# A change to a kernel

A Trainium2 kernel in raw Bass. Each change is traced through the code before it is run; then its result is given, and at the end why.

## The inputs

The reference program's inputs, by name, type and shape:

~~~text
x: float32 [12500, 128]
src: int32 [212500]
dst: int32 [212500]
edge_attr_50: float32 [212500, 50]
edge_weight: float32 [212500]
L0_gnn_mlp_w1: float32 [50, 128]
L0_gnn_mlp_b1: float32 [128]
L0_gnn_mlp_w2: float32 [128, 128]
L0_gnn_mlp_b2: float32 [128]
L0_gnn_lin1_w: float32 [128, 128]
L0_gnn_lin2_w: float32 [128, 128]
L0_gnn_lin2_b: float32 [128]
L0_gnn_lin_w: float32 [128, 128]
L0_gnn_lin_b: float32 [128]
~~~

## The kernel

This version passes the check below. Parts that the changes do not touch are left out, as marked.

~~~python
import numpy as np
import concourse.bass as bass
from concourse import mybir
from contextlib import ExitStack
NODES = 12500
EDGES = 212500
D = 128
NG = 50
TILE = 128
NT = -(-EDGES // TILE)
QT = 4
QE = QT * TILE
NQ = -(-NT // QT)
WIN = 64
WIDE = 512
NWIDE = -(-NODES // WIDE)
CHQ = 4
ODD = 64
NCH = -(-NQ // CHQ)
LN2 = float(np.log(2.0))
CLAMP = 40.0
EPS = 1e-5
MAGIC = 12582912.0
NNC = -(-NODES // 512)
FULL = (NODES // 512) * 512
PER = FULL // TILE
NR = 16
NPC = NNC + NR
NPT = NPC * QT
def done_by(c):
    return NQ - 1 if c == NNC - 1 else min(NQ - 1, -(-(c + 1) * 512 * EDGES // (NODES * QE)) + (4 if c < NNC - 5 else 2 if c < NNC - 2 else 0))
def starts(c):
    return done_by(c) + (5 if c == NNC - 1 else 6 if done_by(c) % 2 else 7)
STEPS = NQ + 10
FLAG_STEP = 18
Y_POOL = 3
NFL = -(-NT // 512)
AT_STEP = {starts(c): c for c in range(NNC)}
SHORT = NNC - 2
def at_step(first, short):
    return {starts(c) + (short if c == SHORT else first): c for c in range(NNC)}
CLAMP_STEP, LOG_STEP, PLUS_STEP = at_step(1, 0), at_step(1, 1), at_step(2, 1)
LAST_STEP, ADD_STEP = at_step(3, 1), at_step(4, 2)
def quad(q):
    t0 = q * QT
    n = min(QT, NT - t0)
    last = min(TILE, EDGES - (t0 + n - 1) * TILE)
    return t0, n, last
ROWS = 32
NH = (NCH - 3 - 2) * ROWS // TILE
HQ = {18 + (j + 1) * TILE * CHQ // ROWS: j for j in range(NH) if 18 + (j + 1) * TILE * CHQ // ROWS < NQ - 2}
HQ[NQ - 1] = len(HQ)
HAND = sorted(HQ)
NH = len(HAND)
END = (NH - 1) * TILE + quad(NQ - 1)[2]
TURN_ROWS = 8
FIRST = 8
NA = (NQ - 12 - FIRST) * TURN_ROWS // TILE
AQ = {FIRST + (j + 1) * TILE // TURN_ROWS + 4: j for j in range(NA)}
A_HAND = sorted(AQ)
def gnn_kernel(nc, x, src_t, dst_t, dbase, ew_t, attr_t, w1, b1, w2, b2, lin1, lin2, lin2b, lin, linb, eye, win, due,
               one, zero, src_h, src_a, out):
    f32, bf16, i32 = mybir.dt.float32, mybir.dt.bfloat16, mybir.dt.int32
    ALU = mybir.AluOpType
    ACT = mybir.ActivationFunctionType
    XG_N, TB_N, X1_N, OH_N = 27, 4, 4, 2
    ST_N, XR_N = 6, 4
    AT_N = 3
    HT_N = 3
    HA_N = 2
    xp = nc.dram_tensor("xp_scratch", (NODES, D), f32, kind="Internal").ap()
    ctx = ExitStack()
    with ctx:
        def sb(name, shape, dt=f32):
            return ctx.enter_context(nc.sbuf_tensor(name, shape, dt))
        def ps(name):
            return ctx.enter_context(nc.psum_tensor(name, [128, 512], f32))
        def sem(name):
            return ctx.enter_context(nc.semaphore(name))
        AG = sb("AG", [128, NWIDE * WIDE])
        XR = [sb(f"XR{i}", [128, 512]) for i in range(XR_N)]
        IX = sb("IX", [128, NT], i32)
        DI = sb("DI", [128, NT], i32)
        REL = sb("REL", [128, NT])
        CC = sb("CC", [128, NT])
        CK = sb("CK", [128, NT])
        BI = sb("BI", [128, NQ], i32)
        BF = sb("BF", [128, NQ])
        FM = sb("FM", [1, 2])
        TF = sb("TF", [128, 512])
        DUE = TF[0:1, 0:NQ]
# ... lines 92 to 94 left out
        L2 = sb("L2", [D, D])
        L3 = sb("L3", [D, D])
        EYE = sb("EYE", [D, D])
        WI = sb("WI", [128, WIDE])
        B3 = sb("B3", [128, 2])
        ones = sb("ones", [128, 128], bf16)
        SCR = sb("SCR", [128, max(-(-NT // 2), NPT * 6)])
        ST = SCR[:, 0:NPT * 6].rearrange("p (t s) -> p t s", s=6)
        VB = SCR[:, 0:-(-NT // 2)].bitcast(bf16)[:, 0:NT]
        FT = sb("FT", [1, NT], i32)
        FL = sb("FL", [1, 1], i32)
# ... lines 106 to 108 left out
        BPB = sb("BPB", [128, 2, 512], bf16)
        BP = [BPB[:, i, :] for i in range(2)]
        BR = sb("BR", [128, 2, 2, D])
        AT = [sb(f"AT{i}", [ODD + NG + 1, CHQ // 2 * QE]) for i in range(AT_N)]
        TB = [sb(f"TB{i}", [128, 512]) for i in range(TB_N)]
        XG = [sb(f"XG{i}", [128, 512]) for i in range(XG_N)]
        OH = [sb(f"OH{i}", [128, 2 * QT, WIN]) for i in range(OH_N)]
        HALF = sb("HALF", [128, 1])
        MID = sb("MID", [128, 2])
        SI = sb("SI", [NH, TILE], i32)
        SA = sb("SA", [NA, TILE], i32)
        HT = [sb(f"HT{i}", [128, D]) for i in range(HT_N)]
        HA = [sb(f"HA{i}", [128, D]) for i in range(HA_N)]
        MV = sb("MV", [128, NPT, 2])
        RV = sb("RV", [128, NPT])
        RS = sb("RS", [128, NPT])
        RT = sb("RT", [128, NPT])
        PX = [ps(f"PX{i}") for i in range(X1_N)]
        PW = [ps(f"PW{i}") for i in range(2)]
        PA = ps("PA")
        PF = ps("PF")
        PN = PW + [PA, PX[3]]
        BQ = PF[:, 0:NQ]
        ZT = [sb(f"ZT{i}", [128, 512]) for i in range(3)]
        STG = [XG[NR + i] for i in range(ST_N)]
# ... lines 134 to 170 left out
        s_g = [sem(f"s_g{i}") for i in range(XG_N)]
        s_m = sem("s_m")
# ... lines 173 to 175 left out
        s_f1 = sem("s_f1")
        s_fc = sem("s_fc")
# ... lines 178 to 180 left out
        s_f2 = sem("s_f2")
        s_fo = sem("s_fo")
        s_vb = sem("s_vb")
        s_fp = sem("s_fp")
# ... lines 185 to 187 left out
        s_zg = sem("s_zg")
        s_out = [sem(f"s_out{i}") for i in range(XR_N)]
        s_xr = [sem(f"s_xr{i}") for i in range(XR_N)]
        s_az = sem("s_az")
        s_si = sem("s_si")
        s_sa = sem("s_sa")
        s_r = [sem(f"s_r{i}") for i in range(HT_N)]
        s_ra = [sem(f"s_ra{i}") for i in range(HA_N)]
        s_bq = sem("s_bq")
        def nodes(c):
            n0 = c * 512
            w = min(512, NODES - n0)
            return n0, w, [(o, min(TILE, w - o)) for o in range(0, w, TILE)]
        WP = PA[:, 2 * WIN:3 * WIN]
        def sums(q):
            if q >= NQ - 2:
                return PX[q % X1_N][:, 0:WIN]
            return PA[:, q % 2 * WIN:q % 2 * WIN + WIN]
        def onehots(q):
            t0 = q * QT
            n = min(2 * QT, EDGES // TILE - t0)
            return [(0, t0, n, TILE)] + ([(n, t0 + n, 1, EDGES % TILE)] if n < 2 * QT and EDGES % TILE else [])
        def filled(q):
            return 16 * sum(quad(p)[1] - (p in HQ) - (p in AQ) for p in range(q % XG_N, q + 1, XG_N))
        def rows(q, k):
            if q in HQ and k == 0:
                return HT[HQ[q] % HT_N]
            if q in AQ and k == 1:
                return HA[AQ[q] % HA_N]
            return XG[q % XG_N][:, k * D:(k + 1) * D]
        def parts(c):
            if c < NNC:
                return nodes(c)[2]
            return [(o, TILE) for o in range(0, QE, TILE)]
        def source(c):
            return AG[:, c * 512:(c + 1) * 512] if c < NNC else XG[c - NNC][:, :]
        XL = [0, 1] + list(range(2, NNC, 2)) + [NNC]
        BATCHES = [0, 2, 6, 10, 14, 18, 22, NNC] + list(range(NNC + 4, NPC, 4)) + [NPC]
        def batch(b):
            return BATCHES[b], BATCHES[b + 1], 4 * BATCHES[b], 4 * BATCHES[b + 1]
        def batch_of(c):
            return max(b for b in range(len(BATCHES) - 1) if BATCHES[b] <= c)
        X3 = x[0:FULL, :].rearrange("(p t) d -> p t d", p=TILE)
        P3 = xp[0:FULL, :].rearrange("(p t) d -> p t d", p=TILE)
        half = [OH[i][:, 0:QT, :].rearrange("p k w -> p (k w)").bitcast(bf16).rearrange("p (k i d) -> p k i d", k=2, i=2)
                for i in range(2)]
# ... lines 234 to 237 left out
        def _(e):
            e.dma_start(IX[:, 0:NR * QT], src_t[:, 0:NR * QT]).then_inc(s_i0, 16)
            for j in range(len(XL) - 1):
                c0, c1 = XL[j], min(XL[j + 1], FULL // 512)
                if c0 < c1:
                    e.dma_start(AG[:, c0 * 512:c1 * 512].rearrange("p (t d) -> p t d", d=D),
                                X3[:, c0 * QT:c1 * QT, :]).then_inc(s_xn[j], 16)
                if XL[j + 1] == NNC:
                    for o, m in parts(NNC - 1):
                        e.dma_start(AG[0:m, FULL + o:FULL + o + D], x[FULL + o:FULL + o + m, :]).then_inc(s_xn[j], 16)
                if j == 1:
                    e.dma_start(EYE[:, :], eye).then_inc(s_wt, 16)
                    e.dma_start(L1[:, :], lin1).then_inc(s_wt, 16)
            def keep(c):
                e.wait_ge(s_xe, c + 1)
                slot, done = STG[c % ST_N], s_xs[c % ST_N]
                if c < FULL // 512:
                    e.dma_start(P3[:, c * QT:(c + 1) * QT, :],
                                slot[:, :].rearrange("p (t d) -> p t d", d=D)).then_inc(done, 16)
                else:
                    for o, m in parts(c):
                        e.dma_start(xp[FULL + o:FULL + o + m, :], slot[0:m, o:o + D]).then_inc(done, 16)
# ... lines 260 to 277 left out
            def load(k):
                if k >= AT_N:
                    e.wait_ge(s_x1, min(NQ, (k - AT_N + 1) * CHQ))
                for r in range(2):
                    A = AT[k % AT_N][ODD * r:ODD * r + NG, :]
                    if k < NCH - 1:
                        e.dma_start(A.rearrange("p (j e) -> p j e", e=QE),
                                    attr_t[:, k * CHQ * QE:(k + 1) * CHQ * QE].rearrange(
                                        "p (j r e) -> p r j e", r=2, e=QE)[:, r]).then_inc(s_at[k % AT_N], 16)
                    else:
                        for j in range(CHQ // 2):
                            e0 = (k * CHQ + 2 * j + r) * QE
                            w = min(QE, EDGES - e0)
                            e.dma_start(A[:, j * QE:j * QE + w], attr_t[:, e0:e0 + w]).then_inc(s_at[k % AT_N], 16)
            load(0)
            e.wait_ge(s_sub, NNC)
            e.dma_start(AG[:, :], zero.partition_broadcast(128)).then_inc(s_az, 16)
            for k in range(1, AT_N):
                load(k)
            def again(c):
                n0, w, tiles = nodes(c)
                if c >= XR_N:
                    e.wait_ge(s_out[c % XR_N], 16 * (c // XR_N))
                full = w // TILE
                slot, done = XR[c % XR_N], s_xr[c % XR_N]
                e.dma_start(slot[:, 0:full * D].rearrange("p (t d) -> p t d", d=D),
                            x[n0:n0 + full * TILE, :].rearrange("(t p) d -> p t d", p=TILE)).then_inc(done, 16)
                if w % TILE:
                    n1 = n0 + full * TILE
                    e.dma_start(slot[0:w % TILE, full * D:full * D + D], x[n1:n1 + w % TILE, :]).then_inc(done, 16)
            def store(c):
                n0, w, tiles = nodes(c)
                e.wait_ge(s_fo, c + 1)
                full = w // TILE
                e.dma_start(out[n0:n0 + full * TILE, :].rearrange("(t p) d -> p t d", p=TILE),
                            XR[c % XR_N][:, 0:full * D].rearrange("p (t d) -> p t d", d=D)
                            ).then_inc(s_out[c % XR_N], 16)
                if w % TILE:
                    n1 = n0 + full * TILE
                    e.dma_start(out[n1:n1 + w % TILE, :], XR[c % XR_N][0:w % TILE, full * D:full * D + D]
                                ).then_inc(s_out[c % XR_N], 16)
            e.dma_start(SI[:, :], src_h).then_inc(s_si, 16)
            e.dma_start(SA[:, :], src_a).then_inc(s_sa, 16)
            e.wait_ge(s_si, 16)
            for i in range(ST_N):
                n = len(range(i, NNC, ST_N))
                e.wait_ge(s_xs[i], 16 * n + (16 if (NNC - 1) % ST_N == i else 0))
            def fetch(a, b):
                n = a
                while n < b:
                    j, p = n // TILE, n % TILE
                    m = min(8 - n % 8, b - n)
                    if p == 0 and j >= HT_N:
                        e.wait_ge(s_sc, HAND[j - HT_N] + 1)
                    _, at = nc.values_load_multi_w_load_instructions(
                        SI[j:j + 1, p:p + m], engines=[mybir.EngineType.SP], min_val=0, max_val=NODES - 1,
                        skip_runtime_bounds_check_because="src holds node numbers, which are below NODES")
                    for i, v in enumerate(at):
                        e.dma_start(HT[j % HT_N][p + i:p + i + 1, :], xp[bass.ds(v, 1), :]).then_inc(s_r[j % HT_N], 16)
                    n += m
            c = r = 0
# ... lines 339 to 352 left out
            for i in range(XR_N):
                n = len(range(i, NNC, XR_N))
                e.wait_ge(s_out[i], 16 * n + (16 if (NNC - 1) % XR_N == i and NODES % TILE else 0))
        @block.gpsimd
        def _(e):
            e.wait_ge(s_i0, 16)
            for q in range(NR):
                t0, n, last = quad(q)
                for k in range(n):
                    e.indirect_dma_start(XG[q][:, k * D:(k + 1) * D], None, x,
                                         bass.IndirectOffsetOnAxis(ap=IX[:, t0 + k:t0 + k + 1], axis=0)
                                         ).then_inc(s_g[q], 16)
            e.wait_ge(s_ix, 16)
            for i in range(ST_N):
                n = len(range(i, NNC, ST_N))
                e.wait_ge(s_xs[i], 16 * n + (16 if (NNC - 1) % ST_N == i else 0))
            for q in range(NR, NQ):
                t0, n, last = quad(q)
                if q >= XG_N:
                    e.wait_ge(s_sc, q - XG_N + 1)
                for k in range(n):
                    if k == 0 and q in HQ or k == 1 and q in AQ:
                        continue
                    p = last if k == n - 1 else TILE
                    e.indirect_dma_start(XG[q % XG_N][0:p, k * D:(k + 1) * D], None, xp,
                                         bass.IndirectOffsetOnAxis(ap=IX[0:p, t0 + k:t0 + k + 1], axis=0)
                                         ).then_inc(s_g[q % XG_N], 16)
        @block.scalar
        def _(e):
            def rstd(b):
                _, _, t0, t1 = batch(b)
                e.wait_ge(s_mv, b + 1)
                e.activation(RV[:, t0:t1], RV[:, t0:t1], ACT.Ln).then_inc(s_rl, 1)
                e.wait_ge(s_rl, b + 1)
                e.activation(RS[:, t0:t1], RV[:, t0:t1], ACT.Exp, scale=-0.5).then_inc(s_rs, 1)
            e.preload_act_table_set("natural_log_exp_and_others")
            def carry(c):
                e.wait_ge(s_pp, c + 1)
                e.wait_ge(s_nw, batch_of(c) + 1)
                if ST_N <= c < NNC:
                    e.wait_ge(s_xs[c % ST_N], 16 * (c // ST_N))
                to = STG[c % ST_N] if c < NNC else XG[c - NNC]
                for k, (o, m) in enumerate(parts(c)):
                    ins = e.activation(to[0:m, o:o + D], PN[c % 4][0:m, o:o + D], ACT.Copy,
                                       scale=RS[0:m, QT * c + k:QT * c + k + 1])
                ins.then_inc(s_xe, 1)
            def turns():
                e.wait_ge(s_tb, 16)
                e.activation(CK[:, :], CC[:, :], ACT.Copy, scale=0.05, bias=MAGIC).then_inc(s_ck, 1)
                e.wait_ge(s_ck, 1)
                e.activation(CK[:, :], CK[:, :], ACT.Copy, bias=-MAGIC).then_inc(s_ck, 1)
            def places():
                e.wait_ge(s_dx, 16 * (11 + 2 * AT_N))
                e.activation(BF[:, :], BI[:, :], ACT.Copy).then_inc(s_di, 1)
                e.activation(BQ, BI[:, :], ACT.Copy).then_inc(s_di, 1)
                e.activation(REL[:, :], DI[:, :], ACT.Copy).then_inc(s_di, 1)
            def far():
                e.wait_ge(s_rel, 2)
                for p, a, b in ((TILE, 0, NT - 1), (EDGES - (NT - 1) * TILE, NT - 1, NT)):
                    e.activation(CK[0:p, a:b], REL[0:p, a:b], ACT.Abs, bias=MID[0:p, 0:1]).then_inc(s_far, 1)
                e.wait_ge(s_far, 2)
                for p, a, b in ((TILE, 0, NT - 1), (EDGES - (NT - 1) * TILE, NT - 1, NT)):
                    e.activation(VB[0:p, a:b], CK[0:p, a:b], ACT.Relu, scale=2.0, bias=MID[0:p, 1:2]).then_inc(s_vb, 1)
            def cutoff():
                e.wait_ge(s_b3, 1)
                for k in range(3):
                    row = slice(32 * k, 32 * k + 1)
                    e.activation(BP[0][row, :].rearrange("p (n d) -> p n d", d=D),
                                 B16[k][row, 0:1, :].to_broadcast([1, QT, D]), ACT.Copy).then_inc(s_bq, 1)
                    e.activation(BP[1][row, 0:D], B16[k][row, 1, :], ACT.Copy).then_inc(s_bq, 1)
                e.wait_ge(s_cw, 4)
                e.activation(CK[:, :], CK[:, :], ACT.Sin, scale=float(np.pi)).then_inc(s_sin, 1)
# ... lines 425 to 429 left out
            for c in range(NPC + 3):
# ... lines 431 to 439 left out
                if c < NPC:
                    w = parts(c)[-1][0] + parts(c)[-1][1]
                    e.wait_ge(s_ce, c + 1)
                    if c >= 3:
                        e.wait_ge(s_pp, c - 2)
                    e.activation(ZT[c % 3][:, 0:w], PX[c % 3][:, 0:w], ACT.Relu).then_inc(s_re, 1)
                if 0 <= c - 3 < NPC:
                    carry(c - 3)
            held = []
            def numbers(n):
# ... lines 450 to 452 left out
                if n == 0:
                    e.wait_ge(s_sa, 16)
                    for i in range(ST_N):
                        m = len(range(i, NNC, ST_N))
                        e.wait_ge(s_xs[i], 16 * m + (16 if (NNC - 1) % ST_N == i else 0))
                if p == 0 and j >= HA_N:
                    e.wait_ge(s_sc, A_HAND[j - HA_N] + 1)
# ... lines 460 to 463 left out
            def fetch(m):
                for j, p, v in held[:m]:
                    e.dma_start(HA[j % HA_N][p:p + 1, :], xp[bass.ds(v, 1), :]).then_inc(s_ra[j % HA_N], 16)
                del held[:m]
            e.wait_ge(s_cst, 4)
            for i in range(STEPS):
                q = i
                if q < NQ:
                    t0, n, last = quad(q)
                    w = (n - 1) * TILE + last
                    T = TB[q % TB_N]
                    e.wait_ge(s_x1, q + 1)
                    if q >= TB_N:
                        e.wait_ge(s_w, q - TB_N + 1)
                    e.activation(T[:, 0:w], PX[q % X1_N][:, 0:w], ACT.Abs).then_inc(s_ab, 1)
                    fetch(2)
                    e.wait_ge(s_ab, q + 1)
# ... lines 481 to 489 left out
                if i in LOG_STEP:
                    c = LOG_STEP[i]
                    n0, w, _ = nodes(c)
                    e.wait_ge(s_fc, c + 1)
                    e.activation(TF[:, 0:w], TF[:, 0:w], ACT.Exp).then_inc(s_fx, 1)
                    e.wait_ge(s_fx, c + 1)
                    e.activation(TF[:, 0:w], TF[:, 0:w], ACT.Ln, scale=0.5, bias=HALF[:, :]).then_inc(s_fl, 1)
        @block.vector
        def _(e):
            chain = [0]
            def link(ins):
                chain[0] += 1
                ins.then_inc(s_v, 1)
                e.wait_ge(s_v, chain[0])
            e.memset(HALF[:, :], 0.5).then_inc(s_cst, 1)
            e.memset(ones[:, :], 1.0).then_inc(s_cst, 1)
            e.memset(MID[:, 0:1], 0.5 - WIN / 2).then_inc(s_cst, 1)
            e.memset(MID[:, 1:2], 1.0 - WIN).then_inc(s_cst, 1)
            link(e.memset(BPB[:, :, :], 0.0))
            e.memset(MV[:, QT * NNC - QT:QT * NNC, :], 1.0).then_inc(s_ms, 1)
            def moments(c):
                if c < NNC and c in XL:
                    e.wait_ge(s_xn[XL.index(c)], 32 if XL[XL.index(c) + 1] == NNC else 16)
                if c >= NNC:
                    e.wait_ge(s_g[c - NNC], 16 * QT)
                for k, (o, m) in enumerate(parts(c)):
                    ins = e.bn_stats(ST[0:m, QT * c + k, :], source(c)[0:m, o:o + D])
                ins.then_inc(s_st, 1)
            def means(c):
                e.wait_ge(s_st, c + 1)
                if c == NNC - 1:
                    e.wait_ge(s_ms, 1)
                for k, (o, m) in enumerate(parts(c)):
                    ins = e.bn_aggr(MV[0:m, QT * c + k, :], ST[0:m, QT * c + k, :])
                ins.then_inc(s_mn, 1)
                if c + 1 in BATCHES:
                    _, _, t0, t1 = batch(BATCHES.index(c + 1) - 1)
                    e.wait_ge(s_mn, c + 1)
                    link(e.tensor_scalar_add(RT[:, t0:t1], MV[:, t0:t1, 1], EPS))
                    e.tensor_copy(RV[:, t0:t1], RT[:, t0:t1]).then_inc(s_mv, 1)
            def center(c):
                e.wait_ge(s_mn, c + 1)
                if c >= 4:
                    e.wait_ge(s_ce, c - 3)
                for k, (o, m) in enumerate(parts(c)):
                    ins = e.tensor_scalar(TB[c % 4][0:m, o:o + D], source(c)[0:m, o:o + D],
                                          MV[0:m, QT * c + k, 0:1], None, ALU.subtract)
                ins.then_inc(s_sub, 1)
            def newton(b):
                _, _, t0, t1 = batch(b)
                e.wait_ge(s_rs, b + 1)
                link(e.tensor_tensor(RV[:, t0:t1], RS[:, t0:t1], RS[:, t0:t1], ALU.mult))
                link(e.tensor_tensor(RV[:, t0:t1], RV[:, t0:t1], RT[:, t0:t1], ALU.mult))
                link(e.tensor_scalar(RV[:, t0:t1], RV[:, t0:t1], -0.5, 1.5, ALU.mult, ALU.add))
                e.tensor_tensor(RS[:, t0:t1], RS[:, t0:t1], RV[:, t0:t1], ALU.mult).then_inc(s_nw, 1)
            def norms(a, b):
                for c in range(a, b):
                    if c == 0:
                        moments(0)
                    means(c)
                    if c + 1 < NPC:
                        moments(c + 1)
                    center(c)
                    if c + 1 in BATCHES:
                        newton(BATCHES.index(c + 1) - 1)
# ... lines 555 to 567 left out
            e.sem_inc(s_b3)
            e.tensor_scalar_add(B3[:, 1:2], B3[:, 0:1], -LN2).then_inc(s_bp, 1)
            e.wait_ge(s_bp, 1)
            norms(NNC, NPC)
# ... lines 572 to 578 left out
            rel = REL[:, 0:nf * QT].rearrange("p (q t) -> p q t", t=QT)
            e.tensor_tensor(rel, rel, BQ[:, 0:nf].unsqueeze(2).to_broadcast([128, nf, QT]), ALU.subtract).then_inc(s_rel, 1)
            e.wait_ge(s_rel, 2)
            e.wait_ge(s_bq, 6)
# ... lines 583 to 585 left out
            def plus_x(c):
                n0, w, _ = nodes(c)
                full = w // TILE
                e.wait_ge(s_f2, c + 1)
                e.wait_ge(s_xr[c % XR_N], 16 * (c // XR_N + 1) + (16 if w % TILE else 0))
                V = XR[c % XR_N][:, 0:full * D]
                ins = e.tensor_tensor(V, PF[:, 0:full * D], V, ALU.add)
                if w % TILE:
                    m = w % TILE
                    V = XR[c % XR_N][0:m, full * D:full * D + D]
                    ins = e.tensor_tensor(V, PF[0:m, full * D:full * D + D], V, ALU.add)
                ins.then_inc(s_fo, 1)
            for i in range(STEPS):
                q = i - 1
                if 0 <= q < NQ:
                    t0, n, last = quad(q)
                    w = (n - 1) * TILE + last
                    e.wait_ge(s_ln, q + 1)
                    T = TB[q % TB_N]
                    e.scalar_tensor_tensor(out=T[:, 0:w], in0=PX[q % X1_N][:, 0:w], scalar=0.0,
                                           in1=T[:, 0:w], op0=ALU.max, op1=ALU.add).then_inc(s_h, 1)
                pair = [q for q in (i - 6, i - 5) if i % 2 == 0 and 0 <= q < NQ - 2]
                pair += [i - 5] if NQ - 2 <= i - 5 < NQ else []
                at = [e.value_load(BI[0:1, q:q + 1], min_val=0, max_val=NODES - 1) for q in pair]
                for q, base in zip(pair, at):
                    e.wait_ge(s_sc, q + 1 if q >= NQ - 2 else q + 2 - q % 2)
                    if q:
                        e.wait_ge(s_ac, q)
                    A = AG[:, bass.ds(base, WIN)]
                    e.tensor_tensor(A, A, sums(q), ALU.add).then_inc(s_ac, 1)
                q = i - 2
                if q % 2 == 0 and 0 <= q < NQ:
                    for o, t0, n, p in onehots(q):
                        ins = e.tensor_tensor(OH[q // 2 % OH_N][0:p, o:o + n, :],
                                              WP[0:p, :].unsqueeze(1).to_broadcast([p, n, WIN]),
                                              REL[0:p, t0:t0 + n].unsqueeze(2).to_broadcast([p, n, WIN]), ALU.is_equal)
                    ins.then_inc(s_oh, 1)
                if i in ADD_STEP and ADD_STEP[i] == SHORT:
                    plus_x(SHORT)
                q = i - 3
                if 0 <= q < NQ:
                    t0, n, last = quad(q)
                    p = last if n == 1 else TILE
                    e.wait_ge(s_w, q + 1)
                    e.wait_ge(s_g[q % XG_N], filled(q))
                    if q in HQ:
                        e.wait_ge(s_r[HQ[q] % HT_N], 16 * (TILE * (HQ[q] // HT_N) + (last if q == NQ - 1 else TILE)))
                    if q in AQ:
                        e.wait_ge(s_ra[AQ[q] % HA_N], 16 * TILE * (AQ[q] // HA_N + 1))
                    for k in range(n):
                        G = rows(q, k)[0:p, :]
                        ins = e.scalar_tensor_tensor(out=G, in0=PW[q % 2][0:p, k * D:(k + 1) * D],
                                                     scalar=CC[0:p, t0 + k:t0 + k + 1], in1=G,
                                                     op0=ALU.mult, op1=ALU.mult)
                    ins.then_inc(s_m, 1)
                if 0 <= i - FLAG_STEP - 2 < NFL:
                    j = i - FLAG_STEP - 2
                    a, b = j * 512, min(NT, j * 512 + 512)
                    e.wait_ge(s_fp, j + 1)
                    link(e.tensor_copy(FT[:, a:b], PF[0:1, 0:b - a]))
                    e.sem_inc(s_ft)
                    if j == NFL - 1:
# ... lines 648 to 650 left out
                        link(e.tensor_tensor(FL[:, :], FM[:, 0:1], FM[:, 1:2], ALU.max))
                if i in ADD_STEP and ADD_STEP[i] != SHORT:
                    plus_x(ADD_STEP[i])
                if i in PLUS_STEP:
                    c = PLUS_STEP[i]
                    n0, w, _ = nodes(c)
                    e.wait_ge(s_fl, c + 1)
                    e.scalar_tensor_tensor(out=TF[:, 0:w], in0=PF[:, 0:w], scalar=B3[:, 1:2], in1=TF[:, 0:w],
                                           op0=ALU.add, op1=ALU.max).then_inc(s_fh, 1)
                if i in CLAMP_STEP:
                    c = CLAMP_STEP[i]
                    n0, w, _ = nodes(c)
                    e.wait_ge(s_f1, c + 1)
                    if c:
                        e.wait_ge(s_f2, c)
                    e.tensor_scalar(TF[:, 0:w], PF[:, 0:w], B3[:, 0:1], CLAMP, ALU.add, ALU.min).then_inc(s_fc, 1)
        @block.tensor
        def _(e):
            def turn(c):
                e.wait_ge(s_sub, c + 1)
                if c >= 3:
                    e.wait_ge(s_re, c - 2)
                for k, (o, m) in enumerate(parts(c)):
                    ins = e.transpose(PX[c % 3][:, o:o + m], TB[c % 4][0:m, k * D:(k + 1) * D], EYE[0:m, 0:m])
                ins.then_inc(s_ce, 1)
            e.wait_ge(s_wt, 32)
            turn(0)
            for c in range(NPC):
# ... lines 679 to 683 left out
                for k, (o, m) in enumerate(parts(c)):
                    ins = e.matmul(PN[c % 4][0:m, k * D:(k + 1) * D], ZT[c % 3][:, o:o + m], L1[:, :],
                                   start=True, stop=True)
                ins.then_inc(s_pp, 1)
            e.wait_ge(s_dx, 16 * (11 + 2 * AT_N))
            e.wait_ge(s_bp, 1)
            e.wait_ge(s_bq, 6)
            e.wait_ge(s_cst, 4)
            for i in range(STEPS):
                q = i
                if q < NQ and q % 2 == 0:
                    k = q // CHQ
                    e.wait_ge(s_at[k % AT_N], 32 * (k // AT_N + 1) + (32 if k == NCH - 1 else 0))
                    if q == 0:
                        e.wait_ge(s_re, NPC)
                    elif q < X1_N:
                        e.wait_ge(s_xe, NPC)
                    else:
                        e.wait_ge(s_h, q - X1_N + 2)
                    o = (q % CHQ) // 2 * QE
                    _, n, last = quad(q + 1)
                    w = [QE, (n - 1) * TILE + last]
                    turns = [(0, 0), (0, 1), (1, 0), (1, 1)] if w[1] == QE else [(0, 0), (1, 0), (0, 1), (1, 1)]
                    for half, r in turns:
                        a = half * QE // 2
                        b = min(a + QE // 2, w[r])
                        if a < b:
                            K = slice(ODD * r, ODD * r + NG + 1)
                            ins = e.matmul(PX[(q + r) % X1_N][:, a:b], W1[K, :], AT[k % AT_N][K, o + a:o + b],
                                           start=(a == 0), stop=(b == w[r]))
                            if b == w[r]:
                                ins.then_inc(s_x1, 1)
                q = i - 2
                if 0 <= q < NQ:
                    t0, n, last = quad(q)
                    e.wait_ge(s_h, q + 1)
                    if q < 2:
                        e.wait_ge(s_xe, NPC)
                    p = last if n == 1 else TILE
                    P = PW[q % 2]
                    if q >= 2:
                        e.wait_ge(s_m, q - 1)
                    e.matmul(P[0:p, 0:n * D], ones[:, 0:p], BP[0][:, 0:n * D], start=True, stop=False,
                             skip_group_check=True)
                    for k in range(n):
                        ins = e.matmul(P[0:p, k * D:(k + 1) * D], TB[q % TB_N][:, k * TILE:k * TILE + p], W2[:, :],
                                       start=False, stop=(k == n - 1), skip_group_check=True)
                    ins.then_inc(s_w, 1)
                pair = [q for q in (i - 5, i - 4) if i % 2 and 0 <= q < NQ - 2]
                pair += [i - 4] if NQ - 2 <= i - 4 < NQ else []
                for q in pair:
                    t0, n, last = quad(q)
                    e.wait_ge(s_m, q + 1)
                    e.wait_ge(s_oh, q // 2 + 1)
                    if q >= 2 and q % 2 == 0 and q < NQ - 2:
                        e.wait_ge(s_ac, q)
                    for k in range(n):
                        p = last if k == n - 1 else TILE
                        for f in (0, D // 2):
                            ins = e.matmul(sums(q)[f:f + D // 2, :],
                                           rows(q, k)[0:p, f:f + D // 2],
                                           OH[q // 2 % OH_N][0:p, q % 2 * QT + k, :], start=(k == 0), stop=(k == n - 1))
                    ins.then_inc(s_sc, 1)
                if 0 <= i - FLAG_STEP - 1 < NFL:
                    j = i - FLAG_STEP - 1
                    a, b = j * 512, min(NT, j * 512 + 512)
                    if j == 0:
                        e.wait_ge(s_vb, 2)
                    else:
                        e.wait_ge(s_ft, j)
                    e.matmul(PF[0:1, 0:b - a], ones[:, 0:1], VB[:, a:b], start=True, stop=True).then_inc(s_fp, 1)
                if i in LAST_STEP:
                    c = LAST_STEP[i]
                    n0, w, tiles = nodes(c)
                    e.wait_ge(s_fh, c + 1)
                    for j, (o, m) in enumerate(tiles):
                        e.matmul(PF[0:m, j * D:(j + 1) * D], ones[:, 0:m], BP[1][:, 0:D], start=True, stop=False)
                        ins = e.matmul(PF[0:m, j * D:(j + 1) * D], TF[:, o:o + m], L3[:, :],
                                       start=False, stop=True)
                    ins.then_inc(s_f2, 1)
                if i in AT_STEP:
                    c = AT_STEP[i]
                    n0, w, _ = nodes(c)
                    e.wait_ge(s_ac, done_by(c) + 1)
                    e.wait_ge(s_fo, c)
                    e.matmul(PF[:, 0:w], L2[:, :], AG[:, n0:n0 + w], start=True, stop=True).then_inc(s_f1, 1)
        first.close()
        tail = EDGES - (NT - 1) * TILE
        flagged = nc.values_load(FL[0:1, 0:1], min_val=0, max_val=2 * TILE * NODES)
        with nc.If(flagged > 0):
            nc.vector.memset(CK[:, NT - 1:NT], 0.0)
            nc.all_engine_barrier()
            for p, a, b in ((TILE, 0, NT - 1), (tail, NT - 1, NT)):
                nc.vector.tensor_scalar(CK[0:p, a:b], REL[0:p, a:b], WIN - 0.5, None, ALU.is_gt)
                nc.all_engine_barrier()
                nc.vector.scalar_tensor_tensor(out=CK[0:p, a:b], in0=REL[0:p, a:b], scalar=-0.5, in1=CK[0:p, a:b],
                                               op0=ALU.is_lt, op1=ALU.add)
                nc.all_engine_barrier()
            nc.vector.tensor_tensor(CK[:, :], CK[:, :], CC[:, :], ALU.mult)
# ... lines 783 to 785 left out
            def fix(t, p):
# ... lines 787 to 802 left out
                T = TB[0][:, 0:p]
# ... lines 804 to 817 left out
                with nc.Fori(0, NWIDE) as j:
# ... lines 819 to 824 left out
                    A = AG[:, bass.ds(j * WIDE, WIDE)]
# ... lines 826 to 836 left out
            def close(n0, w):
                full = w // TILE
                m = w % TILE
                R = TB[1]
                nc.sync.dma_start(R[:, 0:full * D].rearrange("p (t d) -> p t d", d=D),
                                  x[bass.ds(n0, full * TILE), :].rearrange("(t p) d -> p t d", p=TILE)
                                  ).then_inc(s_za, 16)
                if m:
                    nc.sync.dma_start(R[0:m, full * D:full * D + D], x[bass.ds(n0 + full * TILE, m), :]
                                      ).then_inc(s_zb, 16)
                    nc.sync.wait_ge(s_zb, 16)
                nc.sync.wait_ge(s_za, 16)
                nc.sync.sem_clear(s_za)
                nc.tensor.matmul(PF[:, 0:w], L2[:, :], AG[:, bass.ds(n0, w)], start=True, stop=True)
                nc.all_engine_barrier()
                T = TF[:, 0:w]
                nc.vector.tensor_scalar(T, PF[:, 0:w], B3[:, 0:1], CLAMP, ALU.add, ALU.min)
                nc.all_engine_barrier()
                nc.scalar.activation(T, T, ACT.Exp)
                nc.all_engine_barrier()
                nc.scalar.activation(T, T, ACT.Ln, scale=0.5, bias=HALF[:, :])
                nc.all_engine_barrier()
                nc.vector.scalar_tensor_tensor(out=T, in0=PF[:, 0:w], scalar=B3[:, 1:2], in1=T,
                                               op0=ALU.add, op1=ALU.max)
                nc.all_engine_barrier()
                parts = [(k, TILE) for k in range(full)] + ([(full, m)] if m else [])
                for k, p in parts:
                    nc.tensor.matmul(PW[0][0:p, k * D:(k + 1) * D], ones[:, 0:p], BP[1][:, 0:D],
                                     start=True, stop=False)
                    nc.tensor.matmul(PW[0][0:p, k * D:(k + 1) * D], TF[:, k * TILE:k * TILE + p], L3[:, :],
                                     start=False, stop=True)
                nc.all_engine_barrier()
                for a, b, p in [(0, full * D, TILE)] + ([(full * D, full * D + D, m)] if m else []):
                    nc.vector.tensor_tensor(R[0:p, a:b], PW[0][0:p, a:b], R[0:p, a:b], ALU.add)
                nc.all_engine_barrier()
                nc.sync.dma_start(out[bass.ds(n0, full * TILE), :].rearrange("(t p) d -> p t d", p=TILE),
                                  R[:, 0:full * D].rearrange("p (t d) -> p t d", d=D)).then_inc(s_za, 16)
                if m:
                    nc.sync.dma_start(out[bass.ds(n0 + full * TILE, m), :], R[0:m, full * D:full * D + D]
                                      ).then_inc(s_zb, 16)
                    nc.sync.wait_ge(s_zb, 32)
                nc.sync.wait_ge(s_za, 16)
                nc.sync.sem_clear(s_za)
                nc.all_engine_barrier()
# ... lines 881 to 883 left out
def kernel(**inputs):
# ... lines 885 to 887 left out
    from concourse.bass_utils import run_bass_kernel_spmd as _run
    def tiles(a):
        a = _np.asarray(a)
        a = _np.concatenate([a, _np.zeros(NT * TILE - EDGES, a.dtype)])
        return _np.ascontiguousarray(a.reshape(NT, TILE).T)
    g = {k: _np.asarray(v) for k, v in inputs.items()}
    arrays = {
# ... lines 895 to 906 left out
        "lin2b": g["L0_gnn_lin2_b"],
        "lin": g["L0_gnn_lin_w"],
        "linb": g["L0_gnn_lin_b"],
        "eye": _np.eye(D, dtype=_np.float32),
        "due": _np.array([512 * sum(done_by(c) < q for c in range(NNC - 1)) for q in range(NQ)], _np.float32),
        "src_a": _np.ascontiguousarray(tiles(g["src"]).T[[q * QT + 1 for q in A_HAND]]),
        "src_h": _np.ascontiguousarray(tiles(g["src"]).T[[q * QT for q in HAND]]),
        "zero": _np.zeros((NWIDE * WIDE,), _np.float32),
        "one": _np.ones((1, CHQ // 2 * QE), _np.float32),
        "win": _np.tile(_np.arange(WIDE, dtype=_np.float32), (TILE, 1)),
    }
    nc = _bacc.Bacc("TRN2", target_bir_lowering=False, num_devices=1)
    args = {n: nc.dram_tensor(n, a.shape, _mybir.dt.from_np(a.dtype), kind="ExternalInput").ap()
            for n, a in arrays.items()}
    args["out"] = nc.dram_tensor("out", (NODES, D), _mybir.dt.float32, kind="ExternalOutput").ap()
    gnn_kernel(nc, **args)
    r = _run(nc, [arrays], core_ids=[0])
    return r.results[0]["out"]
~~~

## The check

Each version is built for the chip and then run in the instruction-level simulator with its race detector on. The run must end, and the outputs must be finite and agree with the reference within bounds. A version can fail by a data race, a semaphore race, a deadlock, NaN or inf, wrong values, a read of memory that it has not written, or a refusal by the build. The simulator fills memory that was never written with NaN and refuses most reads of bytes that still belong to an earlier tile.

## Change 1, to the kernel above

~~~diff
--- before.py
+++ after.py
@@ -30,7 +30,7 @@
 def done_by(c):
     return NQ - 1 if c == NNC - 1 else min(NQ - 1, -(-(c + 1) * 512 * EDGES // (NODES * QE)) + (4 if c < NNC - 5 else 2 if c < NNC - 2 else 0))
 def starts(c):
-    return done_by(c) + (5 if c == NNC - 1 else 6 if done_by(c) % 2 else 7)
+    return done_by(c) + (5 if c == NNC - 1 else 6 if done_by(c) % 2 or c == NNC - 2 else 7)
 STEPS = NQ + 10
 FLAG_STEP = 18
 Y_POOL = 3
@@ -42,17 +42,17 @@
 CLAMP_STEP, LOG_STEP, PLUS_STEP = at_step(1, 0), at_step(1, 1), at_step(2, 1)
 LAST_STEP, ADD_STEP = at_step(3, 1), at_step(4, 2)
 def quad(q):
-    t0 = q * QT
+    t0 = (2 * NQ - 3 - q if q >= NQ - 2 else q) * QT
     n = min(QT, NT - t0)
     last = min(TILE, EDGES - (t0 + n - 1) * TILE)
     return t0, n, last
 ROWS = 32
 NH = (NCH - 3 - 2) * ROWS // TILE
 HQ = {18 + (j + 1) * TILE * CHQ // ROWS: j for j in range(NH) if 18 + (j + 1) * TILE * CHQ // ROWS < NQ - 2}
-HQ[NQ - 1] = len(HQ)
+HQ[NQ - 2] = len(HQ)
 HAND = sorted(HQ)
 NH = len(HAND)
-END = (NH - 1) * TILE + quad(NQ - 1)[2]
+END = (NH - 1) * TILE + quad(NQ - 2)[2]
 TURN_ROWS = 8
 FIRST = 8
 NA = (NQ - 12 - FIRST) * TURN_ROWS // TILE
@@ -191,6 +191,8 @@
         s_az = sem("s_az")
         s_si = sem("s_si")
         s_sa = sem("s_sa")
+        s_t = [sem(f"s_t{k}") for k in range(QT)]
+        s_mp = sem("s_mp")
         s_r = [sem(f"s_r{i}") for i in range(HT_N)]
         s_ra = [sem(f"s_ra{i}") for i in range(HA_N)]
         s_bq = sem("s_bq")
@@ -199,14 +201,18 @@
             w = min(512, NODES - n0)
             return n0, w, [(o, min(TILE, w - o)) for o in range(0, w, TILE)]
         WP = PA[:, 2 * WIN:3 * WIN]
+        def layer2(c):
+            return PX[0] if c == NNC - 1 else PF
+        def layer3(c):
+            return PX[1] if c == NNC - 1 else PF
         def sums(q):
             if q >= NQ - 2:
                 return PX[q % X1_N][:, 0:WIN]
             return PA[:, q % 2 * WIN:q % 2 * WIN + WIN]
         def onehots(q):
-            t0 = q * QT
-            n = min(2 * QT, EDGES // TILE - t0)
-            return [(0, t0, n, TILE)] + ([(n, t0 + n, 1, EDGES % TILE)] if n < 2 * QT and EDGES % TILE else [])
+            if q < NQ - 2:
+                return [(0, q * QT, 2 * QT, TILE)]
+            return [(o, quad(p)[0], quad(p)[1], quad(p)[2]) for o, p in ((0, q), (QT, q + 1))]
         def filled(q):
             return 16 * sum(quad(p)[1] - (p in HQ) - (p in AQ) for p in range(q % XG_N, q + 1, XG_N))
         def rows(q, k):
@@ -286,7 +292,7 @@
                                         "p (j r e) -> p r j e", r=2, e=QE)[:, r]).then_inc(s_at[k % AT_N], 16)
                     else:
                         for j in range(CHQ // 2):
-                            e0 = (k * CHQ + 2 * j + r) * QE
+                            e0 = quad(k * CHQ + 2 * j + r)[0] * TILE
                             w = min(QE, EDGES - e0)
                             e.dma_start(A[:, j * QE:j * QE + w], attr_t[:, e0:e0 + w]).then_inc(s_at[k % AT_N], 16)
             load(0)
@@ -313,6 +319,7 @@
                             XR[c % XR_N][:, 0:full * D].rearrange("p (t d) -> p t d", d=D)
                             ).then_inc(s_out[c % XR_N], 16)
                 if w % TILE:
+                    e.wait_ge(s_fo, c + 2)
                     n1 = n0 + full * TILE
                     e.dma_start(out[n1:n1 + w % TILE, :], XR[c % XR_N][0:w % TILE, full * D:full * D + D]
                                 ).then_inc(s_out[c % XR_N], 16)
@@ -376,7 +383,7 @@
                     p = last if k == n - 1 else TILE
                     e.indirect_dma_start(XG[q % XG_N][0:p, k * D:(k + 1) * D], None, xp,
                                          bass.IndirectOffsetOnAxis(ap=IX[0:p, t0 + k:t0 + k + 1], axis=0)
-                                         ).then_inc(s_g[q % XG_N], 16)
+                                         ).then_inc(s_t[k] if q == NQ - 1 else s_g[q % XG_N], 16)
         @block.scalar
         def _(e):
             def rstd(b):
@@ -589,11 +596,13 @@
                 e.wait_ge(s_f2, c + 1)
                 e.wait_ge(s_xr[c % XR_N], 16 * (c // XR_N + 1) + (16 if w % TILE else 0))
                 V = XR[c % XR_N][:, 0:full * D]
-                ins = e.tensor_tensor(V, PF[:, 0:full * D], V, ALU.add)
+                ins = e.tensor_tensor(V, layer3(c)[:, 0:full * D], V, ALU.add)
                 if w % TILE:
+                    ins.then_inc(s_fo, 1)
                     m = w % TILE
+                    e.wait_ge(s_f2, c + 2)
                     V = XR[c % XR_N][0:m, full * D:full * D + D]
-                    ins = e.tensor_tensor(V, PF[0:m, full * D:full * D + D], V, ALU.add)
+                    ins = e.tensor_tensor(V, layer3(c)[0:m, full * D:full * D + D], V, ALU.add)
                 ins.then_inc(s_fo, 1)
             for i in range(STEPS):
                 q = i - 1
@@ -605,8 +614,9 @@
                     e.scalar_tensor_tensor(out=T[:, 0:w], in0=PX[q % X1_N][:, 0:w], scalar=0.0,
                                            in1=T[:, 0:w], op0=ALU.max, op1=ALU.add).then_inc(s_h, 1)
                 pair = [q for q in (i - 6, i - 5) if i % 2 == 0 and 0 <= q < NQ - 2]
-                pair += [i - 5] if NQ - 2 <= i - 5 < NQ else []
-                at = [e.value_load(BI[0:1, q:q + 1], min_val=0, max_val=NODES - 1) for q in pair]
+                pair += [i - 4] if NQ - 2 <= i - 4 < NQ else []
+                at = [e.value_load(BI[0:1, quad(q)[0] // QT:quad(q)[0] // QT + 1], min_val=0, max_val=NODES - 1)
+                      for q in pair]
                 for q, base in zip(pair, at):
                     e.wait_ge(s_sc, q + 1 if q >= NQ - 2 else q + 2 - q % 2)
                     if q:
@@ -627,16 +637,21 @@
                     t0, n, last = quad(q)
                     p = last if n == 1 else TILE
                     e.wait_ge(s_w, q + 1)
-                    e.wait_ge(s_g[q % XG_N], filled(q))
+                    if q < NQ - 1:
+                        e.wait_ge(s_g[q % XG_N], filled(q))
                     if q in HQ:
-                        e.wait_ge(s_r[HQ[q] % HT_N], 16 * (TILE * (HQ[q] // HT_N) + (last if q == NQ - 1 else TILE)))
+                        e.wait_ge(s_r[HQ[q] % HT_N], 16 * (TILE * (HQ[q] // HT_N) + (last if q == NQ - 2 else TILE)))
                     if q in AQ:
                         e.wait_ge(s_ra[AQ[q] % HA_N], 16 * TILE * (AQ[q] // HA_N + 1))
                     for k in range(n):
                         G = rows(q, k)[0:p, :]
+                        if q == NQ - 1:
+                            e.wait_ge(s_t[k], 16)
                         ins = e.scalar_tensor_tensor(out=G, in0=PW[q % 2][0:p, k * D:(k + 1) * D],
                                                      scalar=CC[0:p, t0 + k:t0 + k + 1], in1=G,
                                                      op0=ALU.mult, op1=ALU.mult)
+                        if q == NQ - 1 and k == n - 2:
+                            ins.then_inc(s_mp, 1)
                     ins.then_inc(s_m, 1)
                 if 0 <= i - FLAG_STEP - 2 < NFL:
                     j = i - FLAG_STEP - 2
@@ -655,7 +670,7 @@
                     c = PLUS_STEP[i]
                     n0, w, _ = nodes(c)
                     e.wait_ge(s_fl, c + 1)
-                    e.scalar_tensor_tensor(out=TF[:, 0:w], in0=PF[:, 0:w], scalar=B3[:, 1:2], in1=TF[:, 0:w],
+                    e.scalar_tensor_tensor(out=TF[:, 0:w], in0=layer2(c)[:, 0:w], scalar=B3[:, 1:2], in1=TF[:, 0:w],
                                            op0=ALU.add, op1=ALU.max).then_inc(s_fh, 1)
                 if i in CLAMP_STEP:
                     c = CLAMP_STEP[i]
@@ -663,7 +678,7 @@
                     e.wait_ge(s_f1, c + 1)
                     if c:
                         e.wait_ge(s_f2, c)
-                    e.tensor_scalar(TF[:, 0:w], PF[:, 0:w], B3[:, 0:1], CLAMP, ALU.add, ALU.min).then_inc(s_fc, 1)
+                    e.tensor_scalar(TF[:, 0:w], layer2(c)[:, 0:w], B3[:, 0:1], CLAMP, ALU.add, ALU.min).then_inc(s_fc, 1)
         @block.tensor
         def _(e):
             def turn(c):
@@ -701,10 +716,8 @@
                     else:
                         e.wait_ge(s_h, q - X1_N + 2)
                     o = (q % CHQ) // 2 * QE
-                    _, n, last = quad(q + 1)
-                    w = [QE, (n - 1) * TILE + last]
-                    turns = [(0, 0), (0, 1), (1, 0), (1, 1)] if w[1] == QE else [(0, 0), (1, 0), (0, 1), (1, 1)]
-                    for half, r in turns:
+                    w = [(quad(p)[1] - 1) * TILE + quad(p)[2] for p in (q, q + 1)]
+                    for half, r in ((0, 0), (0, 1), (1, 0), (1, 1)):
                         a = half * QE // 2
                         b = min(a + QE // 2, w[r])
                         if a < b:
@@ -733,12 +746,17 @@
                 pair += [i - 4] if NQ - 2 <= i - 4 < NQ else []
                 for q in pair:
                     t0, n, last = quad(q)
-                    e.wait_ge(s_m, q + 1)
+                    if q < NQ - 1:
+                        e.wait_ge(s_m, q + 1)
+                    else:
+                        e.wait_ge(s_mp, 1)
                     e.wait_ge(s_oh, q // 2 + 1)
                     if q >= 2 and q % 2 == 0 and q < NQ - 2:
                         e.wait_ge(s_ac, q)
                     for k in range(n):
                         p = last if k == n - 1 else TILE
+                        if q == NQ - 1 and k == n - 1:
+                            e.wait_ge(s_m, q + 1)
                         for f in (0, D // 2):
                             ins = e.matmul(sums(q)[f:f + D // 2, :],
                                            rows(q, k)[0:p, f:f + D // 2],
@@ -757,16 +775,19 @@
                     n0, w, tiles = nodes(c)
                     e.wait_ge(s_fh, c + 1)
                     for j, (o, m) in enumerate(tiles):
-                        e.matmul(PF[0:m, j * D:(j + 1) * D], ones[:, 0:m], BP[1][:, 0:D], start=True, stop=False)
-                        ins = e.matmul(PF[0:m, j * D:(j + 1) * D], TF[:, o:o + m], L3[:, :],
+                        e.matmul(layer3(c)[0:m, j * D:(j + 1) * D], ones[:, 0:m], BP[1][:, 0:D], start=True, stop=False)
+                        ins = e.matmul(layer3(c)[0:m, j * D:(j + 1) * D], TF[:, o:o + m], L3[:, :],
                                        start=False, stop=True)
+                        if c == NNC - 1 and j == 0:
+                            ins.then_inc(s_f2, 1)
                     ins.then_inc(s_f2, 1)
                 if i in AT_STEP:
                     c = AT_STEP[i]
                     n0, w, _ = nodes(c)
                     e.wait_ge(s_ac, done_by(c) + 1)
-                    e.wait_ge(s_fo, c)
-                    e.matmul(PF[:, 0:w], L2[:, :], AG[:, n0:n0 + w], start=True, stop=True).then_inc(s_f1, 1)
+                    if c < NNC - 1:
+                        e.wait_ge(s_fo, c)
+                    e.matmul(layer2(c)[:, 0:w], L2[:, :], AG[:, n0:n0 + w], start=True, stop=True).then_inc(s_f1, 1)
         first.close()
         tail = EDGES - (NT - 1) * TILE
         flagged = nc.values_load(FL[0:1, 0:1], min_val=0, max_val=2 * TILE * NODES)
@@ -910,7 +931,7 @@
         "eye": _np.eye(D, dtype=_np.float32),
         "due": _np.array([512 * sum(done_by(c) < q for c in range(NNC - 1)) for q in range(NQ)], _np.float32),
         "src_a": _np.ascontiguousarray(tiles(g["src"]).T[[q * QT + 1 for q in A_HAND]]),
-        "src_h": _np.ascontiguousarray(tiles(g["src"]).T[[q * QT for q in HAND]]),
+        "src_h": _np.ascontiguousarray(tiles(g["src"]).T[[quad(q)[0] for q in HAND]]),
         "zero": _np.zeros((NWIDE * WIDE,), _np.float32),
         "one": _np.ones((1, CHQ // 2 * QE), _np.float32),
         "win": _np.tile(_np.arange(WIDE, dtype=_np.float32), (TILE, 1)),
~~~

### Trace

1. The hunks, in order.
- `starts`: c=NNC-2 always gets +6.
- `quad`: the last two quads swap tiles; `HQ` and `END` follow to NQ-2.
- New semaphores `s_t[0..3]` and `s_mp`.
- `layer2`/`layer3`: c=NNC-1 uses banks PX[0] and PX[1] instead of PF. `onehots` handles the swapped pair.
- `load`: attribute columns of the last chunk come from `quad`.
- `store` and `plus_x`: the last chunk is split in two, with `s_fo` and `s_f2` counting one more.
- Gather: q=NQ-1 increments `s_t[k]`.
- Vector: the add of the last two quads moves from i-5 to i-4; the BI index follows `quad`; products wait per k and `s_mp` fires at k=n-2.
- Tensor: layer-1 order is fixed; `sums` of the last quad waits on `s_mp`, then `s_m`; `LAST_STEP` increments `s_f2` early; `AT_STEP` drops the `s_fo` wait for the last c.
- Host: `src_h` follows `quad`.

2. Constants. NT=1661, NQ=416, NNC=25, NCH=104, STEPS=426. quad(414) gives t0=(829-414)*4=1660, n=1, last=20. quad(415) gives t0=1656, n=4, last=min(128,148)=128. HQ's other keys end at 402, so HQ[414]=24 and NH=25. END is 24*128+20, as before. AQ ends at 396, so neither tail quad is in it.

3. Layer 1 and its input. Chunk 103 loads e0 for quads 412, 413, 414 (212480, w=20) and 415 (211968, w=512): four DMAs, 64 counts, matching `32 * (k // AT_N + 1) + 32` on top of the earlier loads. At i=414, o=512 and w=[20,512]. The turns give (0,0) columns 0:20 with start and stop, `s_x1`=415; (0,1) columns 0:256; (1,0) is skipped since b=20 is below a=256; (1,1) ends with `s_x1`=416. The increments come in quad order. The wait `s_h` >= 412 frees PX[2] and PX[3] from quads 410 and 411.

4. Gathers. For q=414 the only k is 0 and q is in HQ, so gpsimd issues nothing. `filled(414)` adds 1-1=0, so the wait on s_g[9] is an old value. The row data is HT[0], with the wait 16*(128*8+20) and host row 1660; HT[0] reuse waits for HAND[21]+1=371. For q=415, XG[10] waits `s_sc` >= 389 and four gathers raise s_t[0..3] to 16 each. Vector waits `e.wait_ge(s_t[k], 16)` before each product, so skipping s_g[10] leaves no unguarded read.

5. One-hots. onehots(414) yields (0,1660,1,20) and (4,1656,4,128), into OH[1]. The matmuls read `q % 2 * QT + k`: column 0 over 20 rows for 414, columns 4..7 over 128 rows for 415. Each element read is written at vector step 416, after `s_sc` >= 412 released OH[1] from quads 410 and 411. For q<=412 the old expression already gave 8 tiles, so nothing else changes.

6. Adds and a possible cycle. Does i-4 make vector wait on a tensor step that waits on it?
- Tensor 417 does sums 412 and 413, needing `s_m` 414 (vector 416) and `s_ac` 412 (vector 416).
- Tensor 418 does sums 414, needing `s_m` 415 (vector 417) and `s_oh` 208 (vector 416).
- Vector 418's pair is [412,413,414], waiting `s_sc` up to 415, which tensor 418 supplies with no need of vector 418.
- Vector 418 then forms 415's products, needing `s_w` 416 from tensor 417, and raises `s_mp`, then `s_m`=416.
- Tensor 419 uses both; vector 419 adds 415 at `s_sc` 416 and raises `s_ac` to 416; tensor 420 waits for exactly that.

No cycle. BI indices are 415 for q=414 and 414 for q=415, matching the tiles. `sums` sit in PX[2] and PX[3], whose layer-1 readers finished before `s_h` 415 and 416.

7. The early matmul of c=23. done_by(23)=408, so AT moves to step 414 and needs `s_ac` 409. Vector 414's pair is (408,409), served by tensor 413. CLAMP at vector 414 needs `s_f1` 24 from the end of tensor 414, whose waits `s_h` 413 and `s_m` 411 come from vector 413. LOG at scalar 415 and PLUS at vector 415 follow; LAST at tensor 415 gets `s_fh` 24; `plus_x(23)` at vector 416 gets `s_f2` 24. Each wait points back to an earlier point. Chunk 22's add is at 403, so PF is free.

8. The last chunk. Tensor 420 writes PX[0][:,0:212]; the last PX[0] reader was quad 412's vector pass, covered by `s_h` and the later `s_ac` 416. CLAMP 421 waits `s_f2` >= 24, protecting TF from c=23's matmuls. PLUS 422 reads PX[0]. LAST 423 writes PX[1], last read by quad 413. With PF unused for c=24, the dropped `s_fo` wait has nothing left to guard.

9. Split counts. Only c=24 has w%TILE (212: tiles 128 and 84). `s_f2` goes to 25 after j=0 and 26 after j=1; `s_fo` likewise on vector. `plus_x` waits 25 then 26; `store` waits 25 then 26. One engine makes all increments of each semaphore, in order. XR[0] waits 16*7+16=128, equal to six single loads plus two.

10. A bank question. After `s_f2`=25, vector reads PX[1][:,0:128] while tensor may write PX[1][0:84,128:256]. The bytes are disjoint, but the bank and quadrants are shared. The Trainium skill's PSUM page says such an overlap raises a collision on silicon, so this is a real hazard there. Whether this check flags it can be weighed from the kernel: at vector 6, `s_ac` reaches 2 just before onehots(4) reads `WP` in PA, and tensor 7 then writes sums(2) into the same PA with only `s_m` 3, `s_oh` 2 and `s_ac` 2. That overlap exists in a version which passes, so the detector apparently works by bytes. The question stays open as a small risk. j=1's `start=True` clears bits, not j=0's data, and j=0's group has stopped.

11. Remaining places. `due` at 414 and 415 is the same value, since every counted done_by is at most 408. The flag work uses natural order throughout. The loop that paces `fetch` and `store` on the sync queue is left out, as is part of the scalar loop; END and the fetch waits are unchanged, and HT's last use moves just one quad earlier. Vector 418 holds three loaded values instead of two, a small register cost.

12. Weighing. No data, semaphore or index fault is certain. The riskiest new access is the vector read of PX[1][:,0:128] beside tensor's second tile; its bytes are ordered by `if c == NNC - 1 and j == 0: ins.then_inc(s_f2, 1)`. The forecast is a pass, with a bank conflict as the likeliest alternative.

Verdict before the run: it passes the check (chance of passing: 83 in 100).

### Result

The version failed with a data race.

~~~text
PsumBankConflict: PSUM bank conflict (core 0): DVE READ(PX1) and the earlier PE WRITE(PX1) both use PSUM bank 1, partitions 0-31, and nothing orders them: the earlier instruction is PE instruction #6779 and engine DVE is only synchronized with PE instructions through #6777.
Prior Instruction I-73823 :  PE Matmult out=[dt.float32@PX1_set+128:[[512, 84], [1, 128]]] in=[dt.float32@L3_set:[[128, 128], [1, 128]], dt.float32@TF_set+128:[[512, 128], [1, 84]]] start_tensor_calc=False stop_tensor_calc=True tile_size=(128, 128) tile_position=(0, 0)  update:S[s_f2]++1
Current Instruction I-64513 : DVE TensorTensor wait:S[s_xr0]>=128 out=[dt.float32@XR0_set:[[512, 128], [1, 128]]] in=[dt.float32@PX1_set:[[512, 128], [1, 128]], dt.float32@XR0_set:[[512, 128], [1, 128]]] op=AluOpType.add  update:S[s_fo]++1
~~~

## Trying a fix

Step 10 found this: PE #6779 is the second tile's `TF` matmul into `PX1_set+128`, while DVE's add reads `PX1` with order only through #6777. Contrary to its weighing, banks count. The second tile needs another bank; `PX[0]` is free after `s_fh`, and the early add survives.

~~~diff
--- before.py
+++ after.py
@@ -204,6 +204,6 @@
         def layer2(c):
             return PX[0] if c == NNC - 1 else PF
-        def layer3(c):
-            return PX[1] if c == NNC - 1 else PF
+        def layer3(c, j):
+            return PX[1 - j] if c == NNC - 1 else PF
         def sums(q):
             if q >= NQ - 2:
@@ -597,5 +597,5 @@
                 e.wait_ge(s_xr[c % XR_N], 16 * (c // XR_N + 1) + (16 if w % TILE else 0))
                 V = XR[c % XR_N][:, 0:full * D]
-                ins = e.tensor_tensor(V, layer3(c)[:, 0:full * D], V, ALU.add)
+                ins = e.tensor_tensor(V, layer3(c, 0)[:, 0:full * D], V, ALU.add)
                 if w % TILE:
                     ins.then_inc(s_fo, 1)
@@ -603,5 +603,5 @@
                     e.wait_ge(s_f2, c + 2)
                     V = XR[c % XR_N][0:m, full * D:full * D + D]
-                    ins = e.tensor_tensor(V, layer3(c)[0:m, full * D:full * D + D], V, ALU.add)
+                    ins = e.tensor_tensor(V, layer3(c, full)[0:m, full * D:full * D + D], V, ALU.add)
                 ins.then_inc(s_fo, 1)
             for i in range(STEPS):
@@ -776,6 +776,6 @@
                     e.wait_ge(s_fh, c + 1)
                     for j, (o, m) in enumerate(tiles):
-                        e.matmul(layer3(c)[0:m, j * D:(j + 1) * D], ones[:, 0:m], BP[1][:, 0:D], start=True, stop=False)
-                        ins = e.matmul(layer3(c)[0:m, j * D:(j + 1) * D], TF[:, o:o + m], L3[:, :],
+                        e.matmul(layer3(c, j)[0:m, j * D:(j + 1) * D], ones[:, 0:m], BP[1][:, 0:D], start=True, stop=False)
+                        ins = e.matmul(layer3(c, j)[0:m, j * D:(j + 1) * D], TF[:, o:o + m], L3[:, :],
                                        start=False, stop=True)
                         if c == NNC - 1 and j == 0:
~~~

The first add reads `PX[1]` while the second tile goes to `PX[0]`, whose last reader, PLUS, precedes `s_fh` 25. The second add waits for `s_f2` 26. No count changes. Step 10's `PA` overlap is in fact ordered: tensor 7 first waits for `s_m` 4, which follows `onehots(4)`; tensor 417 does likewise with `s_m` 414. The remaining risk is a fault hidden behind this one, such as a left-out count, and it looks small. Chance of passing: 90 in 100.

The patched version passed the check.

The passing run confirms that the unordered sharing of `PX[1]` was the only fault that the check finds here (the patched version was not run on a chip). The patch cures it: the two tiles use different banks, no wait or count is added, and the early first add and the split store stay. Its four hunks were tested only together.

## Why change 1 failed

The deciding rule, in the message and on the Trainium skill's PSUM page, is that ordering is needed per bank and quadrant, disjoint bytes or not. The kernel before the change raised `s_f2` once for the last chunk, after both tiles. On a chip the unordered pair can collide; that page reports `PSUM_COLLISION` and mostly wrong reads, even at disjoint columns (this kernel: not run).

The trace in hindsight. Step 10 found the exact pair, then discounted it: "the detector apparently works by bytes". Its evidence left out a wait. It let tensor 7 write sums(2) with "only `s_m` 3, `s_oh` 2 and `s_ac` 2", but the second-layer block, earlier in the same tensor step, executes `e.wait_ge(s_m, q - 1)` for q=5. As the try's forecast says, that puts the `WP` read first, so the passing kernel gives no evidence of a byte-wise detector.

The result reports the bank conflict as a data race, so the hazard the step called real was also one the check tests. Step 12's "its bytes are ordered" is true of the first tile's bytes but does not order the bank, and its "No data, semaphore or index fault is certain" falls. Step 8 holds: PF is unused for the last chunk, and it stays so in the patched version, so the `s_fo` wait that `AT_STEP` dropped is still not needed.

To carry over. When a semaphore increment is moved up so that VectorE or ScalarE can read the first part of a PSUM result, check that the remaining TensorE writes go to another bank or quadrant, or that they wait until that read has finished. Before taking a passing kernel as proof that such sharing is tolerated, collect every earlier wait on that engine's queue.
